# A change to a kernel

A Trainium2 kernel in raw Bass. Each change is traced through the code before it is run; then its result is given, and at the end why.

## The inputs

From the reference program:

~~~python
kernel_name = 'mk_gnn_preln_d2_gnn_r16_1deaf7'
~~~

The reference program's inputs, by name, type and shape:

~~~text
x: float32 [6250, 256]
src: int32 [100000]
dst: int32 [100000]
L0_gnn_Wp1: float32 [256, 256]
L0_gnn_bp1: float32 [256]
L0_gnn_Wm1: float32 [256, 512]
L0_gnn_bm1: float32 [256]
L0_gnn_Wm2: float32 [256, 512]
L0_gnn_bm2: float32 [256]
L0_gnn_Wm3: float32 [256, 512]
L0_gnn_bm3: float32 [256]
L0_gnn_ln2_g: float32 [256]
L0_gnn_ln2_b: float32 [256]
L0_gnn_ln3_g: float32 [256]
L0_gnn_ln3_b: float32 [256]
L1_gnn_Wq: float32 [256, 256]
L1_gnn_bq: float32 [256]
L1_gnn_Wk: float32 [256, 256]
L1_gnn_bk: float32 [256]
L1_gnn_Wv: float32 [256, 256]
L1_gnn_bv: float32 [256]
L1_gnn_Wo: float32 [256, 256]
L1_gnn_bo: float32 [256]
~~~

## The kernel

This version passes the check below. Parts that the changes do not touch are left out, as marked.

~~~python
from contextlib import ExitStack
import concourse.bass as bass
from concourse import mybir
F32, BF16, I32, I16 = mybir.dt.float32, mybir.dt.bfloat16, mybir.dt.int32, mybir.dt.int16
ALU, ACT, AX = mybir.AluOpType, mybir.ActivationFunctionType, mybir.AxisListType
P = 128
D = 256
KC = D // P
HEADS = 8
HD = D // HEADS
EPS = 1e-5
NEG = -1e30
# ... lines 13 to 15 left out
STATE = ACC + HEADS
SLOT = 4
R = 3
UN = 7
J = 9
C = 3
STEPS = J // C
T = 3
UB = 3
W = 1024
COLS = W.bit_length() - 1
LEVELS = COLS + P.bit_length() - 1
NODES = 8192
class Count:
    def __init__(self, sem, start=0):
        self.sem, self.base = sem, start
    def of(self, i, u, per=UN):
        return self.base + (i * per + (u + 1))
    def close(self, n):
        self.base += n
class Chain:
    def __init__(self, eng, sem):
        self.eng, self.sem, self.base = eng, sem, 0
# ... lines 39 to 42 left out
    def link(self, ins):
        self.eng.wait_ge(self.sem, self.inc(ins))
# ... lines 45 to 61 left out
def gnn_kernel(nc, x, src, dst, wp1, bp1, wm1, bm1, wm2, bm2, wm3, bm3, g2, b2, g3, b3,
               wq, bq, wk, bk, wv, bv, wo, bo, out):
    N, E = x.shape[0], src.shape[0]
    NT = -(-N // P)
    NT = -(-NT // UN) * UN
    TAIL = N - (NT - 1) * P
    NB = -(-(-(-E // P)) // J)
    NB = -(-NB // UB) * UB
# ... lines 70 to 92 left out
    def rows(v, n=P):
        return bass.AP(tensor=v.tensor, offset=v.offset, ap=[[0, n], [1, v.shape[0]]])
    with ExitStack() as top:
# ... lines 96 to 101 left out
        def sem(name):
            return top.enter_context(nc.semaphore(name))
        X = sb(top, "X", [P, NT, D])
# ... lines 105 to 109 left out
        ident = sb(top, "ident", [P, P])
        node_ix = sb(top, "node_ix", [P, NT], I32)
        node_ix2 = sb(top, "node_ix2", [P, NT], I32)
        fix_ix = sb(top, "fix_ix", [P, C], I32)
        row_fix_ix = sb(top, "row_fix_ix", [P, R], I32)
        flag = sb(top, "flag", [P, C])
# ... lines 116 to 127 left out
        trio = top.enter_context(nc.psum_tensor("trio", [P, 3 * 512], F32))
        wide = top.enter_context(nc.psum_tensor("wide", [P, 3 * 512], F32))
        tail = top.enter_context(nc.psum_tensor("tail", [P, 2 * 512], F32))
        bank = [t[:, n * 512:(n + 1) * 512] for t in (trio, wide) for n in range(3)] + [tail[:, n * 512:(n + 1) * 512] for n in range(2)]
        bank = bank[0:3] + [bank[6]] + bank[3:6] + [bank[7]]
# ... lines 133 to 135 left out
        s_misc = Count(sem("s_misc"))
        s_misc2 = Count(sem("s_misc2"))
        c_stat, c_sd, c_norm, c_h, c_T, c_hT, c_mm, c_y, c_z, c_out, c_ix = (
            Count(sem(n), UN) for n in ("c_stat", "c_sd", "c_norm", "c_h", "c_T", "c_hT", "c_mm", "c_y", "c_z",
                                    "c_out", "c_ix"))
        c_keep = Count(sem("c_keep"), UN)
        counts = (c_stat, c_sd, c_norm, c_h, c_T, c_hT, c_mm, c_y, c_z, c_out, c_ix, c_keep)
        s_gat = [Count(sem(f"s_gat{u}")) for u in range(UN)]
        s_cur = [Count(sem(f"s_cur{u}")) for u in range(UN)]
        s_st = [Count(sem(f"s_st{u}")) for u in range(UN)]
        s_put = [sem(f"s_put{u}") for u in range(UN)]
        s_tile = [Count(sem(f"s_tile{b}")) for b in range(UB)]
        s_eg = [Count(sem(f"s_eg{b}")) for b in range(UB)]
        s_last = [Count(sem(f"s_last{j}")) for j in range(STEPS)]
        s_hs = [Count(sem(f"s_hs{b}")) for b in range(UB)]
        c_eix, c_taken, c_batch, c_w, c_e = (Count(sem(n)) for n in ("c_eix", "c_taken", "c_batch", "c_w", "c_e"))
        c_fold, c_state = Count(sem("c_fold")), Count(sem("c_state"))
# ... lines 153 to 159 stand in the diff
        def ring(stack, name, width=D):
            return sb(stack, name, [P, UN, width])
        def hold(eng, who, sem, value):
            eng.wait_ge(sem, value)
            eng.sem_inc(s_held[who], 1)
        TURNED = (0, 1, 0, 1, 0, 1, 0)
        PRODUCT = (0, 1, 2, 0, 1, 2, 1)
        def prior(u, ring):
# ... lines 168 to 173 stand in the diff
            return bank[3 + 2 * PRODUCT[u]][:, :]
# ... lines 175 to 181 stand in the diff
                self.weights = weights
                self.zrow = sb(st, "zrow", [1, D + STATE])
                self.pad2 = sb(st, "pad2", [1, 2], I32)
            def pool(self, g):
                zrow, pad2 = self.zrow, self.pad2
                g.memset(X[:, NT - 1, :], 0.0).then_inc(s_const, 1)
                g.memset(eps[:, :], EPS).then_inc(s_const, 1)
                g.memset(ident[:, :], 0.0).then_inc(s_const, 1)
# ... lines 190 to 195 stand in the diff
                g.memset(pad2[:, :], PAD).then_inc(s_const, 1)
                g.memset(row_node[:, :], PAD).then_inc(s_const, 1)
                g.memset(ones[:, :], 1.0).then_inc(s_const, 1)
                g.wait_ge(s_const, 10)
                g.memset(zrow[:, D + D:D + ACC], 1.0).then_inc(s_const, 1)
                whole = (P - 1) // 16 * 16
                for dest, v in ((src_ix, src), (dst_ix, dst)):
                    for first, last in ((0, whole), (whole, P - 1)):
                        g.dma_start(dest[first:last, 0:CH], v[first * CH:last * CH].rearrange("(p j) -> p j", j=CH)).then_inc(s_lists, 16)
# ... lines 205 to 218 stand in the diff
                sp.dma_start(ahist[NOROW:NOROW + 1, :], self.zrow[:, D:D + STATE]).then_inc(s_load, 16)
                for w, keys in keys_of.items():
                    sp.dma_start(keys[0:1].rearrange("(a b) -> a b", a=1), self.pad2[:, 0:1]).then_inc(s_load, 16)
                    sp.dma_start(keys[P * w + 1:P * w + 2].rearrange("(a b) -> a b", a=1), self.pad2[:, 1:2]).then_inc(s_load, 16)
# ... lines 223 to 229 stand in the diff
                parts, start = [], 0
                for size in (CH + 2, CH + 2, CH + 1, CH, CH):
                    parts.append(space[:, start:start + size])
# ... lines 233 to 240 left out
            def pool(self, g):
                g.iota(self.jpi[:, :], [[1, self.chains], [self.chains, self.CH // self.chains]], base=0, channel_multiplier=0).then_inc(s_const, 1)
                g.iota(self.first_i[:, :], [[0, 1]], base=0, channel_multiplier=self.CH).then_inc(s_const, 1)
# ... lines 244 to 248 left out
            def vector(self, v):
# ... lines 250 to 266 left out
                chain.link(v.tensor_reduce(end[:, :], chained(jp[:, :]), AX.X, ALU.min))
# ... lines 268 to 272 left out
            def close(self):
                s_misc2.close(32)
        def norm_stages(v, a, of_y):
# ... lines 276 to 288 left out
            def sqrt(i, u):
                a.wait_ge(c_stat.sem, c_stat.of(i, u))
                a.activation(sd[:, u:u + 1], mv[:, u, 1:2], ACT.Sqrt, bias=eps[:, 0:1]).then_inc(c_sd.sem, 1)
# ... lines 292 to 297 stand in the diff
                def _(v):
                    stats, recip, _ = norm_stages(v, None, lambda i, u: X[:, i * UN + u, :])
                    def arrived(i, u):
# ... lines 301 to 316 left out
                def _(a):
# ... lines 318 to 320 left out
                    def relu(i, u):
                        a.wait_ge(c_norm.sem, c_norm.of(i, u))
                        a.wait_ge(c_T.sem, c_T.of(i - 1, u))
                        a.activation(h[:, u, :], X[:, i * UN + u, :], ACT.Relu, bias=nmr[:, bass.ds(i * UN + u, 1)],
                                     scale=rstd[:, bass.ds(i * UN + u, 1)]).then_inc(c_h.sem, 1)
# ... lines 326 to 340 stand in the diff
                        pe.wait_ge(c_out.sem, c_out.of(i, prior(u, PRODUCT)))
                        for w, place in weights:
                            for k in range(KC):
                                m = pe.matmul(place(u), hT[:, u, k * P:(k + 1) * P], w(k), start=(k == 0), stop=(k == KC - 1))
# ... lines 345 to 363 left out
                if stores:
                    @blk.sync
                    def _(sp):
                        if start:
                            for c in counts:
                                sp.sem_inc(c.sem, UN)
                            start.rows(sp, 0)
# ... lines 371 to 386 left out
            for c in (c_stat, c_sd, c_norm, c_h, c_T, c_hT, c_mm, c_out):
# ... lines 388 to 390 left out
        def max_pass(G, side, tiles, carry, marks=None):
            state = bank[3][:, 0:2 * D].rearrange("p (c f) -> p c f", c=2)
            state2 = bank[6][:, D:2 * D]
            with block() as blk:
                @blk.gpsimd
                def _(g):
# ... lines 397 to 399 left out
                    def gather(i, b):
                        g.wait_ge(c_eix.sem, c_eix.of(i, b, UB))
                        g.wait_ge(s_hs[b].sem, s_hs[b].base + i * 16)
                        for k in range(J):
# ... lines 404 to 409 stand in the diff
                        if n < NB:
                            v.tensor_copy(ix[:, b, 0:J].rearrange("p (j c) -> p c j", c=C),
                                          src_ix[:, 0:CH].rearrange("p (c s) -> p c s", c=C)[:, :, n * STEPS:(n + 1) * STEPS]).then_inc(c_eix.sem, 1)
# ... lines 413 to 417 left out
                    v.memset(G[UB - 1][:, J - C:J, :], 0.0).then_inc(c_fold.sem, 2)
                    def fold(k):
                        def stage(i, b):
                            n, (j, c) = i * UB + b, divmod(k, C)
                            step = n * STEPS + j
                            if n == NB - 1:
                                if c == 0:
                                    v.wait_ge(s_last[j].sem, s_last[j].base + 16 * C)
# ... lines 426 to 429 left out
                            at = c * (CH // C) + step
# ... lines 431 to 434 left out
                            if k == 2 * C - 1:
                                place((b + 2) % UB, n + 2)
                        return stage
                    fillers, own = side.vector(v), {side.KEEP_AT: tiles.vector(v)}
                    stages = []
                    for k in range(J):
                        stages += [(0, fold(k))] + fillers.get(k, []) + own.get(k, [])
                    staged(v, NB, UB, stages)
                    v.wait_ge(s_hs[0].sem, s_hs[0].base + (NB // UB) * 16)
# ... lines 444 to 449 stand in the diff
                        marks.sync(sp)
                    side.sync(sp)
                    def store(i, b):
                        if i * UB + b == NB - 1:
                            for j in range(STEPS):
                                sp.wait_ge(c_fold.sem, c_fold.base + 2 + 2 * (STEPS * (NB - 1) + j + 1))
                                sp.dma_start(hist_p[:, (NB - 1) * J + j * C:(NB - 1) * J + (j + 1) * C, :], G[b][:, j * C:(j + 1) * C, :]).then_inc(s_hs[b].sem, 16)
                            return
                        sp.wait_ge(c_fold.sem, c_fold.base + 2 + 2 * STEPS * (i * UB + b + 1))
                        sp.dma_start(hist_p[:, bass.ds((i * UB + b) * J, J), :], G[b][:, :, :]).then_inc(s_hs[b].sem, 16)
                    staged(sp, NB, UB, tiles.sync(sp) + [(0, store)])
                    side.last_sync(sp)
                    for b in range(UB):
                        sp.wait_ge(s_hs[b].sem, s_hs[b].base + (NB // UB + (STEPS - 1) * (b == UB - 1)) * 16)
                @blk.tensor
                def _(pe):
                    staged(pe, NB, UB, side.tensor(pe, *tiles.tensor(pe)))
                    carry.tensor(pe)
                @blk.scalar
                def _(a):
                    def keep_state(step):
                        n, j = divmod(step, STEPS)
                        of = G[n % UB][:, j * C:(j + 1) * C, :]
                        a.wait_ge(c_fold.sem, c_fold.base + 2 * step + 3)
                        a.activation(state, of[:, 0:2, :], ACT.Copy).then_inc(c_state.sem, 1)
                        a.wait_ge(c_fold.sem, c_fold.base + 2 * step + 4)
                        a.activation(state2, of[:, 2, :], ACT.Copy).then_inc(c_state.sem, 1)
                    def keep_step(j):
                        def stage(i, b):
                            step = (i * UB + b) * STEPS + j
                            if step < NB * STEPS - 1:
                                keep_state(step)
                        return stage
                    fill, evac = tiles.scalar(a)
                    keep_state(-1)
                    staged(a, NB, UB, [(0, keep_step(0))] + side.scalar(a, evac) + fill + [(0, keep_step(j)) for j in range(1, STEPS)])
            c_eix.close(NB)
            c_fold.close(2 * NB * STEPS + 2)
            c_state.close(2 * NB * STEPS)
            for b in range(UB):
                s_eg[b].close((NB // UB - (b == UB - 1)) * 16 * J)
                s_hs[b].close((NB // UB + (STEPS - 1) * (b == UB - 1)) * 16)
            for c in s_last:
                c.close(16 * C)
# ... lines 494 to 498 left out
        class LayerInput:
# ... lines 500 to 510 left out
            def scalar(self, a):
# ... lines 512 to 515 left out
                def evac(i, b):
                    a.wait_ge(c_T.sem, c_T.of(i, b, UB))
                    a.activation(self.hT[:, :], self.turned, ACT.Copy).then_inc(c_hT.sem, 1)
# ... lines 519 to 524 left out
            def tensor(self, pe):
# ... lines 526 to 534 left out
                def multiply(i, b):
                    pe.wait_ge(c_hT.sem, c_hT.of(i, b, UB))
# ... lines 537 to 540 left out
            def close(self):
                for c in (c_T, c_hT, c_mm, c_keep):
                    c.close(NT)
                if self.from_x:
                    c_h.close(NT)
                else:
                    for b in range(UB):
                        s_tile[b].close(len(range(b, NT, UB)) * 16)
        def is_first(i, b, k=0, first=1):
            return isinstance(i, int) and i * UB + b < first and k == 0
        def times(i, b, per, k=None):
            return i * (UB * per) + (b * per + (per if k is None else k))
        class Sort:
# ... lines 554 to 562 left out
                self.before = sb(st, "before", [NT, P, 2])
# ... lines 564 to 671 left out
            def make_perm(self, v, m):
                if 0 <= m < self.perm.shape[1]:
                    first = m < LEVELS - COLS
# ... lines 675 to 717 left out
        class Degrees:
# ... lines 719 to 766 left out
            def vector(self, v):
                def make(to, key, width, j):
                    def stage(i, b):
# ... lines 770 to 773 left out
                        v.wait_ge(c_state.sem, c_state.base + 2 * (n * STEPS + j) + 2)
# ... lines 775 to 784 left out
                found = self.find(v)
# ... lines 786 to 798 left out
            def swap_counts(self, pe):
                pe.wait_ge(self.sort.perms, self.sort.perms_all)
                pe.wait_ge(s_dve.sem, s_dve.base + 1)
                pe.matmul(self.sums, self.sort.perm[:, self.LOW.bit_length() - 1, :], self.f_sums, start=True, stop=True).then_inc(s_pe.sem, 1)
            def sum_up(self, pe):
                pe.wait_ge(s_dve.sem, s_dve.base + 2)
# ... lines 805 to 808 left out
            def turn_ranks(self, pe):
                pe.wait_ge(s_dve.sem, s_dve.base + 3)
# ... lines 811 to 813 left out
            def copy_counts(self, v):
                v.wait_ge(self.mm, self.BATCHES)
                chain.link(v.tensor_copy(self.f_sums, self.sums))
                v.sem_inc(s_dve.sem, 1)
                yield
            def own_rows(self, v):
# ... lines 820 to 838 left out
                v.sem_inc(s_dve.sem, 1)
                yield
            def place_nodes(self, v):
# ... lines 842 to 906 left out
                v.sem_inc(s_dve.sem, 1)
                yield
                yield from divide(v, rows_upto[:, :], RP, end_row[:, :], end_col[:, :], self.f_ti, self.f_has)
            def keep_ranks(self, v):
                v.wait_ge(s_pe.sem, s_pe.base + 3)
                chain.link(v.tensor_copy(self.sort.before[:, :, :].rearrange("t p k -> t k p"), self.turned.rearrange("t (k p) -> t k p", k=2)))
                v.sem_inc(s_dve.sem, 1)
                yield
            def pool(self, g):
                return lambda i, b: None
            def sync(self, sp):
                pass
            def last_sync(self, sp):
                before = self.sort.before
                sp.wait_ge(s_dve.sem, s_dve.base + 4)
# ... lines 922 to 941 left out
            def close(self):
                s_dve.close(4)
                s_pe.close(3)
# ... lines 945 to 954 left out
            def pool(self, g):
                return lambda i, b: None
# ... lines 957 to 964 left out
            def close(self):
                pass
        class Spread:
            KEEP_AT = 7
            LOOK, FIND, TAKE, BEGIN = 1, 4, 7, 14
            def __init__(self, st, sort, fresh):
# ... lines 971 to 975 left out
                self.first = sb(st, "first", [P, 2])
                self.own_i, self.own, self.at = sb(st, "own_i", [P, 1], I32), sb(st, "own", [P, 1]), sb(st, "at", [P, 1], I32)
                self.value, self.iota = trio[:, 0:SL], wide[:, 0:SL]
                self.looked, self.found, self.stored, self.taken = (sem("spread_" + n) for n in ("looked", "found", "stored", "taken"))
# ... lines 980 to 993 left out
            def pool(self, g):
                def stage(i, b):
                    n = i * UB + b
                    if n == self.LOOK:
                        g.wait_ge(self.sort.table, 16)
                        g.indirect_dma_start(self.first[:, :], None, before_row, bass.IndirectOffsetOnAxis(row_node[:, 0:1], 0)).then_inc(self.looked, 16)
                    if n == self.TAKE:
                        g.wait_ge(self.stored, 16)
                        g.wait_ge(self.found, 1)
                        g.indirect_dma_start(self.window[:, :], None, in_order, bass.IndirectOffsetOnAxis(self.at[:, 0:1], 0)).then_inc(self.taken, 16)
                return stage
            def vector(self, v):
                def find(i, b):
                    if i * UB + b == self.FIND:
                        v.wait_ge(self.looked, 16)
                        v.wait_ge(chain.sem, self.need)
                        v.tensor_tensor(self.at[:, :], self.first[:, 0:1], self.own[:, :], ALU.add).then_inc(self.found, 1)
# ... lines 1011 to 1089 left out
            def close(self):
                pass
        class RowNodes:
            def __init__(self, space):
# ... lines 1094 to 1100 left out
                self.made, self.mm = Count(sem("node_made"), 0), Count(sem("node_mm"), 0)
# ... lines 1102 to 1104 left out
            def pool(self, g):
                g.iota(self.ti, [[1, RP]], base=0, channel_multiplier=0).then_inc(s_const, 1)
# ... lines 1107 to 1119 left out
            def tensor(self, pe):
                def count(i, u):
                    pe.wait_ge(self.made.sem, self.made.base + (i * (UN * 3) + (u + 1) * 3))
                    first = isinstance(i, int) and i * UN + u == 0
# ... lines 1124 to 1130 left out
        def pass_flags(v, flags, made, chains):
            return v.tensor_tensor(made.rearrange("p (n c) -> p n c", c=chains), ident[:, :, None].to_broadcast([P, P, chains]),
                                   flags[:, None, :].to_broadcast([P, P, chains]), ALU.mult)
        class Carry:
            def __init__(self, G, blocked, first):
                self.G, self.blocked, self.first, self.all = G, blocked, first, P * C
                room = G[0][:, :, :].rearrange("p k f -> p (k f)")
                self.last = G[UB - 1][:, J - C:J, :]
                self.made = room[:, 0:self.all]
                self.scanned = room[:, self.all:(1 + KC) * self.all].rearrange("p (k n) -> p k n", k=KC)
                self.found = room[:, (1 + KC) * self.all:(1 + KC) * self.all + C * D].rearrange("p (c f) -> p c f", c=C)
                self.carried = wide.rearrange("p (c x) -> p c x", c=C)[:, :, 0:D]
                self.m0 = s_misc.base
            def chains_of(self, ap):
                return ap.rearrange("p (n c) -> p c n", c=C)
            def tensor(self, pe):
                pe.wait_ge(s_carry.sem, s_carry.base + 1)
                for k in range(KC):
                    for c in range(C):
                        t = pe.transpose(self.chains_of(bank[k][:, 0:self.all])[:, c, :], self.last[:, c, k * P:(k + 1) * P], ident[:, :])
                t.then_inc(s_turned.sem, 1)
                if self.first:
                    pe.matmul(bank[7][:, 0:self.all], ones[:, :], self.made, start=True, stop=True).then_inc(s_turned.sem, 1)
                pe.wait_ge(s_carry.sem, s_carry.base + 2)
                for c in range(C):
                    for k in range(KC):
                        t = pe.transpose(self.carried[:, c, k * P:(k + 1) * P], self.chains_of(self.scanned[:, k, :])[:, c, :], ident[:, :])
                t.then_inc(s_turned.sem, 1)
            def prepare(self, v):
                chain.link(v.memset(self.scanned[:, :, 0:1], NEG))
                if self.first:
                    chain.link(pass_flags(v, flag, self.made, C))
            def scan(self, v):
                v.wait_ge(s_turned.sem, s_turned.base + 1 + self.first)
                if self.first:
                    chain.link(v.tensor_scalar(self.blocked[:, :], bank[7][:, 0:self.all], NEG, None, ALU.mult))
                for k in range(KC):
                    chain.inc(v.tensor_tensor_scan(self.scanned[:, k, 1:self.all], self.blocked[:, 0:self.all - 1], bank[k][:, 0:self.all - 1], NEG, ALU.add, ALU.max))
                v.wait_ge(chain.sem, chain.base)
                v.sem_inc(s_carry.sem, 1)
# ... lines 1171 to 1194 stand in the diff
            def _(g):
# ... lines 1196 to 1202 stand in the diff
                    g.indirect_dma_start(pool[:, u, 0:width], None, table, bass.IndirectOffsetOnAxis(rows_of[:, t:t + 1], 0)).then_inc(s_gat[u].sem, 16)
                staged(g, NT, UN, [(0, gather)])
        class Ahead:
            FIRST, EVERY = 20, 3
            def __init__(self, sort):
                self.given = [x[:, :].rearrange("p (k n) -> p k n", k=KC)[:, :, 0:D] for x in sort.full]
                self.bias = [x[:, 0:D] for x in sort.half]
                self.loads = [(self.given[0], chunks(wq)), (self.given[1], chunks(wk)), (w_kv[:, :, D:KV], chunks(wv)),
                              (self.bias[0], rows(bq)), (self.bias[1], rows(bk)), (v_kv[:, D:KV], rows(bv))]
# ... lines 1212 to 1220 left out
            def scalar(self, a):
                def move(to, given, scale):
                    def stage(i, u):
                        a.wait_ge(s_misc2.sem, self.loaded)
                        a.activation(to.rearrange("p (h d) -> p h d", h=HEADS), given.rearrange("p (d h) -> p h d", h=HEADS), ACT.Copy, scale=scale)
                    return stage
                return [(self.FIRST + self.EVERY * n, move(*m), 1) for n, m in enumerate(self.moves)]
            def close(self):
                s_misc2.close(16 * len(self.loads))
        def combine(G, U, w, gain, bias, to_table, carry, beside=None, ahead=None):
            residual = gain is not None
            with scope() as st, block() as blk:
                hT, o, pool = (ring(st, n) for n in ("hT", "o", "pool"))
# ... lines 1234 to 1237 left out
                node_gathers(blk, pool, hist, D, node_ix, carry, nodes)
                final = c_out if residual else c_z
                store_at = 11 if residual else 7
                def turned(u):
                    return bank[PRODUCT[u]][:, 0:D]
                def small(u):
                    return bank[3 + PRODUCT[u]][:, 0:D]
                @blk.vector
                def _(v):
# ... lines 1247 to 1253 stand in the diff
                        if residual:
                            v.wait_ge(s_cur[u].sem, s_cur[u].base + (i * 16 + 16))
                            v.scalar_tensor_tensor(out=y[:, u, :], in0=small(u), scalar=0.0, in1=cur[:, u, :],
                                                   op0=ALU.max, op1=ALU.add).then_inc(c_y.sem, 1)
                        else:
                            v.tensor_tensor(y[:, u, :], small(u), U[:, i * UN + u, :], ALU.add).then_inc(c_y.sem, 1)
# ... lines 1260 to 1262 left out
                    def scale(i, u):
# ... lines 1264 to 1269 left out
                        else:
                            v.tensor_tensor(X[:, i * UN + u, :], o[:, u, :], X[:, i * UN + u, :], ALU.add).then_inc(c_out.sem, 1)
                    stages = [(5, join)]
# ... lines 1273 to 1280 left out
                def _(a):
                    _, _, sqrt = norm_stages(None, a, None)
                    def evac(i, u):
                        a.wait_ge(c_T.sem, c_T.of(i, u))
                        a.wait_ge(c_mm.sem, c_mm.of(i - 1, u))
                        a.activation(hT[:, u, :], turned(u), ACT.Copy).then_inc(c_hT.sem, 1)
# ... lines 1287 to 1303 left out
                def _(pe):
                    def turn(i, u):
                        pe.wait_ge(s_gat[u].sem, s_gat[u].base + (i * 16 + 16))
                        pe.wait_ge(c_hT.sem, c_hT.of(i, prior(u, PRODUCT)))
                        for k in range(KC):
                            t = pe.transpose(turned(u)[:, k * P:(k + 1) * P], pool[:, u, k * P:(k + 1) * P], ident[:, :])
                        t.then_inc(c_T.sem, 1)
                    def multiply(i, u):
                        pe.wait_ge(c_hT.sem, c_hT.of(i, u))
                        pe.wait_ge(c_y.sem, c_y.of(i, prior(u, PRODUCT)))
                        if residual:
                            pe.matmul(small(u), ident[:, :], U[:, i * UN + u, :], start=True, stop=False)
                        for k in range(KC):
                            m = pe.matmul(small(u), hT[:, u, k * P:(k + 1) * P], w[:, k, :], start=(k == 0 and not residual), stop=(k == KC - 1))
                        m.then_inc(c_mm.sem, 1)
                    staged(pe, NT, UN, [(2, turn), (4, multiply)] + (nodes.tensor(pe) if nodes else []))
                if residual or to_table:
                    @blk.sync
                    def _(sp):
                        def load(i, u):
                            sp.wait_ge(c_y.sem, c_y.of(i - 1, u))
                            sp.dma_start(cur[:, u, :], tab_t[bass.ds(i * UN + u, 1), :, :].rearrange("a p f -> p (a f)")).then_inc(s_cur[u].sem, 16)
# ... lines 1326 to 1332 stand in the diff
                            for u in range(UN):
                                sp.wait_ge(s_st[u].sem, s_st[u].base + NT // UN * 16)
            if ahead:
                ahead.close()
            for c in (c_T, c_hT, c_mm, c_y, c_z):
                c.close(NT)
            carry.close()
# ... lines 1340 to 1346 left out
        def attention_pass(st, state, empty):
# ... lines 1348 to 1363 left out
            wts = [bank[6][:, b * 128:b * 128 + (SLOT + 1) * R * HEADS].rearrange("p (e r h) -> p e r h", r=R, h=HEADS) for b in range(UB)]
            held = tail[:, 0:R * ACC].rearrange("p (r f) -> p r f", f=ACC)
            HALF = SLOT * R // 2
            first = trio[:, 0:HALF * D].rearrange("p (k f) -> p k f", f=D)
# ... lines 1368 to 1373 left out
            with block() as blk:
# ... lines 1375 to 1396 left out
                def _(v):
# ... lines 1398 to 1450 left out
                        keep("before", n, v.tensor_tensor(s[:, SLOT, :, :], state[(b - 1) % UB][:, :, ACC:STATE],
                                                          reset_of[:, :, n:n + 1].to_broadcast([P, R, HEADS]), ALU.add))
# ... lines 1453 to 1481 left out
                    def top(i, b):
                        n = i * UB + b
                        waits("row_max", n)
                        v.wait_ge(s_hs[b].sem, s_hs[b].base + i * 16)
# ... lines 1486 to 1496 left out
                def _(a):
                    def bring(i, b):
# ... lines 1499 to 1504 left out
                        a.activation(query, qs[i % QB][:, :, 0, :], ACT.Copy).then_inc(c_query, 1)
# ... lines 1506 to 1510 left out
                def _(sp):
                    def store(i, b):
                        sp.wait_ge(c_batch.sem, c_batch.of(i, b, UB))
                        sp.dma_start(ahist_p[:, bass.ds((i * UB + b) * R, R), :], state[b][:, :, :]).then_inc(s_hs[b].sem, 16)
                    staged(sp, NBA, UB, [(0, store)])
                    for b in range(UB):
                        sp.wait_ge(s_hs[b].sem, s_hs[b].base + (NBA // UB) * 16)
# ... lines 1518 to 1523 left out
        def carry_attention(state):
            last = state[UB - 1]
            G8 = P // HEADS
            ALL = P * R
            with ExitStack() as st, block() as blk:
# ... lines 1529 to 1533 left out
                found = sb(st, "found", [P, R, STATE])
# ... lines 1535 to 1537 left out
                turned = [bank[k][:, 0:ALL] for k in range(4)]
                made, blocked = sb(st, "made", [P, ALL]), sb(st, "blocked", [P, ALL])
                carried = wide.rearrange("p (r x) -> p r x", r=R)
                m0 = s_misc.base
# ... lines 1542 to 1544 left out
                def _(pe):
                    pe.wait_ge(s_dve.sem, s_dve.base + 1)
# ... lines 1547 to 1551 left out
                    pe.matmul(bank[7][:, 0:ALL], ones[:, :], made[:, :], start=True, stop=True).then_inc(s_pe.sem, 1)
                    pe.wait_ge(s_dve.sem, s_dve.base + 3)
# ... lines 1554 to 1558 left out
                def _(a):
                    a.wait_ge(s_dve.sem, s_dve.base + 2)
                    a.activation(ar[:, :, :], ar[:, :, :], ACT.Exp).then_inc(c_e.sem, 1)
                    a.wait_ge(s_dve.sem, s_dve.base + 4)
                    a.activation(e2[:, :, :, :], e2[:, :, :, :], ACT.Exp).then_inc(c_e.sem, 1)
                @blk.vector
                def _(v):
# ... lines 1566 to 1570 left out
                    v.sem_inc(s_dve.sem, 1)
# ... lines 1572 to 1579 left out
                    v.sem_inc(s_dve.sem, 1)
# ... lines 1581 to 1585 left out
                    v.sem_inc(s_dve.sem, 1)
                    v.wait_ge(s_pe.sem, s_pe.base + 2)
                    v.wait_ge(s_misc.sem, m0 + 16 * R)
# ... lines 1589 to 1592 left out
                    v.sem_inc(s_dve.sem, 1)
# ... lines 1594 to 1599 left out
                    chain.link(v.tensor_tensor(by_head(add[:, :, :]), by_head(carried[:, :, 0:ACC]), factor(1), ALU.mult))
                    chain.link(v.tensor_tensor(found[:, :, 0:ACC], found[:, :, 0:ACC], add[:, :, :], ALU.add))
                    v.sem_inc(s_dve.sem, 1)
                @blk.gpsimd
                def _(g):
                    g.wait_ge(s_dve.sem, s_dve.base + 1)
                    for r in range(R):
                        g.indirect_dma_start(found[:, r, :], None, ahist, bass.IndirectOffsetOnAxis(row_fix_ix[:, r:r + 1], 0),
                                             bounds_check=NOROW - 1, oob_is_err=False).then_inc(s_misc.sem, 16)
                    g.wait_ge(s_dve.sem, s_dve.base + 5)
                    for r in range(R):
                        g.indirect_dma_start(ahist, bass.IndirectOffsetOnAxis(row_fix_ix[:, r:r + 1], 0), found[:, r, :], None,
                                             bounds_check=NOROW - 1, oob_is_err=False).then_inc(s_misc.sem, 16)
                    g.wait_ge(s_misc.sem, m0 + 32 * R)
            s_pe.close(2)
            s_dve.close(5)
            c_e.close(2)
            s_misc.close(32 * R)
        def finish(w, bias):
            with ExitStack() as st, block() as blk:
                rz = sb(st, "rz", [P, UN, HEADS])
                h, hT, o, pool = ring(st, "h"), ring(st, "hT"), ring(st, "o"), ring(st, "pool", STATE)
                node_gathers(blk, pool, ahist, STATE, node_ix2)
                @blk.vector
                def _(v):
# ... lines 1625 to 1632 left out
                    def join(i, u):
                        v.wait_ge(c_mm.sem, c_mm.of(i, u))
                        v.wait_ge(s_st[u].sem, s_st[u].base + i * 16)
                        at = chain.inc(v.tensor_tensor(o[:, u, :], ps_small(u), bias[:, :], ALU.add))
                        yield
                        v.wait_ge(chain.sem, at)
                        v.tensor_tensor(o[:, u, :], o[:, u, :], X[:, i * UN + u, :], ALU.add).then_inc(c_out.sem, 1)
                    staged(v, NT, UN, [(3, divide), (7, join)])
                @blk.scalar
                def _(a):
# ... lines 1643 to 1657 stand in the diff
                        pe.wait_ge(c_out.sem, c_out.of(i, prior(u, PRODUCT)))
                        for k in range(KC):
                            m = pe.matmul(ps_small(u), hT[:, u, k * P:(k + 1) * P], w[:, k, :], start=(k == 0), stop=(k == KC - 1))
                        m.then_inc(c_mm.sem, 1)
                    staged(pe, NT, UN, [(4, turn), (6, multiply)])
                @blk.sync
                def _(sp):
# ... lines 1665 to 1669 left out
                    sp.dma_start(out[(NT - 1) * P:N, :], o[0:TAIL, UN - 1, :]).then_inc(s_st[UN - 1].sem, 16)
# ... lines 1671 to 1673 left out
        def all_loaded():
            with block() as blk:
                @blk.sync
                def _(sp):
                    sp.wait_ge(s_load, load_base[0])
                    sp.wait_ge(s_lists, (6 + 13) * 16)
        def chunks(w):
            return w.rearrange("(k p) n -> p k n", p=P)
        weights = sb(top, "weights", [P, 6 * KC * D + 7 * D])
        FREED = 4 * KC * D + D
        def parts_of(start, *sizes):
            parts = []
            for size in sizes:
                parts.append(weights[:, start:start + size])
# ... lines 1688 to 1698 left out
        next_queries = weights[:, 0:R * T * D].rearrange("p (r t f) -> p r t f", r=R, t=T)
        assert KC * D + KC * KV + D + KV <= FREED and R * T * D <= FREED
        with scope() as l0:
# ... lines 1702 to 1720 left out
            with scope() as g:
                G = [sb(g, f"G{b}", [P, J, D]) for b in range(UB)]
# ... lines 1723 to 1725 left out
                with scope() as c:
                    degrees = Degrees(c, sort)
                    marks = Marks(c, dst_ix, CH, reset, fix_ix, flag, degrees.hot[:, :].bitcast(F32), C)
                    carry = Carry(G, blocked, 1)
                    max_pass(G, degrees, LayerInput(c, w_m1a, v_m1, True), carry, marks)
                combine(G, U, w_m1b, None, None, True, carry, RowNodes(G[1][:, :, :].rearrange("p k f -> p (k f)").bitcast(BF16)))
                with scope() as c:
                    carry = Carry(G, blocked, 0)
                    max_pass(G, Sorting(sort), LayerInput(c, w_m2a, v_m2, False), carry)
                combine(G, U, w_m2b, v_g2, v_b2, True, carry)
                with scope() as c:
                    row_marks = Marks(c, row_node, RP, row_reset, row_fix_ix, row_flag, sort.perm[:, :, :].rearrange("p m f -> p (m f)"), R)
                    carry = Carry(G, blocked, 0)
# ... lines 1739 to 1789 left out
~~~

## The check

Each version is built for the chip and then run in the instruction-level simulator with its race detector on. The run must end, and the outputs must be finite and agree with the reference within bounds. A version can fail by a data race, a semaphore race, a deadlock, NaN or inf, wrong values, a read of memory that it has not written, or a refusal by the build. The simulator fills memory that was never written with NaN and refuses most reads of bytes that still belong to an earlier tile.

## Change 1, to the kernel above

~~~diff
--- before.py
+++ after.py
@@ -153,7 +153,7 @@
         s_held = {"vector": sem("s_held_v"), "pool": sem("s_held_p")}
         s_pe = Count(sem("s_pe"))
         s_dve = Count(sem("s_dve"))
-        s_carry, s_turned = Count(sem("s_carry")), Count(sem("s_turned"))
+        s_carry, s_turned, s_joined = Count(sem("s_carry")), Count(sem("s_turned")), Count(sem("s_joined"))
         chain = Chain(nc.vector, sem("chain"))
         def block():
             return nc.Block()
@@ -168,6 +168,8 @@
             return next(v for v in range(u - 1, u - UN - 1, -1) if ring[v % UN] == ring[u])
         def ps_T(u):
             return bank[TURNED[u]][:, 0:D]
+        def ps_T3(u):
+            return bank[(0, 1, 3)[PRODUCT[u]]][:, 0:D]
         def ps_small(u):
             return bank[2 + 2 * PRODUCT[u]][:, 0:D]
         def ps_wide(u):
@@ -175,7 +177,7 @@
         ones = sb(top, "ones", [P, P])
         keys_of = {w: nc.dram_tensor(f"keys{w}", [P * w + 2], I32, kind="Internal").ap() for w in (CH, RP)}
         s_rows = [sem(f"s_rows{c}") for c in range(NT // UN)]
-        s_lists = sem("s_lists")
+        s_lists, s_tail = sem("s_lists"), sem("s_tail")
         loads = 6
         class Start:
             def __init__(self, st, weights):
@@ -190,6 +192,8 @@
                 g.wait_ge(s_const, 3)
                 g.affine_select(out=ident[:, :], in_=ident[:, :], compare_op=ALU.not_equal, fill=1.0,
                                 base=0, pattern=[[-1, P]], channel_multiplier=1).then_inc(s_const, 1)
+                for c in range(1, NT // UN):
+                    self.rows(g, c)
                 g.memset(src_ix[:, :], PAD).then_inc(s_const, 1)
                 g.memset(dst_ix[:, :], PAD).then_inc(s_const, 1)
                 g.memset(zrow[:, :], 0.0).then_inc(s_const, 1)
@@ -205,14 +209,12 @@
                     g.dma_start(dest[P - 1:P, 0:LASTE], v[(P - 1) * CH:E].rearrange("(p j) -> p j", p=1)).then_inc(s_lists, 16)
                 for dest, source in self.weights:
                     g.dma_start(dest, source).then_inc(s_lists, 16)
-            def rows(self, sp, c):
+            def rows(self, eng, c):
                 tiles = min(UN, NT - 1 - c * UN)
-                sp.dma_start(X[:, c * UN:c * UN + tiles, :], x[c * UN * P:(c * UN + tiles) * P, :].rearrange("(t p) f -> p t f", p=P)).then_inc(s_rows[c], 16)
+                eng.dma_start(X[:, c * UN:c * UN + tiles, :], x[c * UN * P:(c * UN + tiles) * P, :].rearrange("(t p) f -> p t f", p=P)).then_inc(s_rows[c], 16)
             def sync(self, sp):
-                for c in range(1, NT // UN):
-                    self.rows(sp, c)
                 sp.wait_ge(s_const, 1)
-                sp.dma_start(X[0:TAIL, NT - 1, :], x[(NT - 1) * P:N, :]).then_inc(s_rows[NT // UN - 1], 16)
+                sp.dma_start(X[0:TAIL, NT - 1, :], x[(NT - 1) * P:N, :]).then_inc(s_tail, 16)
             def small(self, sp):
                 sp.wait_ge(s_const, 11)
                 sp.dma_start(hist[EMPTY:EMPTY + 1, :], self.zrow[:, 0:D]).then_inc(s_load, 16)
@@ -223,7 +225,9 @@
             def await_rows(self, v, t):
                 if t % UN == 0:
                     c = t // UN
-                    v.wait_ge(s_rows[c], 16 if c < NT // UN - 1 else 32)
+                    v.wait_ge(s_rows[c], 16)
+                if t == NT - 1:
+                    v.wait_ge(s_tail, 16)
         class Marks:
             def __init__(self, st, order, CH, reset, fix, flag, space, chains):
                 self.order, self.CH, self.reset, self.fix, self.flag, self.chains = order, CH, reset, fix, flag, chains
@@ -292,6 +296,7 @@
             return stats, recip, sqrt
         def project(weights, emit, stores, store_sp, per_out, now, later, beside=None, scatter=None, start=None):
             loaded = s_misc2.base + 16 * len(now)
+            turned, banks = (ps_T3, PRODUCT) if len(weights) == 1 else (ps_T, TURNED)
             with scope() as st, block() as blk:
                 h, hT = ring(st, "h"), ring(st, "hT")
                 @blk.vector
@@ -326,15 +331,15 @@
                     def evac(i, u):
                         a.wait_ge(c_T.sem, c_T.of(i, u))
                         a.wait_ge(c_mm.sem, c_mm.of(i - 1, u))
-                        a.activation(hT[:, u, :], ps_T(u), ACT.Copy).then_inc(c_hT.sem, 1)
+                        a.activation(hT[:, u, :], turned(u), ACT.Copy).then_inc(c_hT.sem, 1)
                     staged(a, NT, UN, [(1, sqrt), (3, relu), (5, evac)])
                 @blk.tensor
                 def _(pe):
                     def turn(i, u):
                         pe.wait_ge(c_h.sem, c_h.of(i, u))
-                        pe.wait_ge(c_hT.sem, c_hT.of(i, prior(u, TURNED)))
+                        pe.wait_ge(c_hT.sem, c_hT.of(i, prior(u, banks)))
                         for k in range(KC):
-                            t = pe.transpose(ps_T(u)[:, k * P:(k + 1) * P], h[:, u, k * P:(k + 1) * P], ident[:, :])
+                            t = pe.transpose(turned(u)[:, k * P:(k + 1) * P], h[:, u, k * P:(k + 1) * P], ident[:, :])
                         t.then_inc(c_T.sem, 1)
                     def multiply(i, u):
                         pe.wait_ge(c_hT.sem, c_hT.of(i, u))
@@ -404,6 +409,9 @@
                             landed = s_last[k // C] if i * UB + b == NB - 1 else s_eg[b]
                             g.indirect_dma_start(G[b][:, k, :], None, tab, bass.IndirectOffsetOnAxis(ix[:, b, k:k + 1], 0)).then_inc(landed.sem, 16)
                     staged(g, NB, UB, [(0, gather), (0, side.pool(g))])
+                    for b in range(UB):
+                        g.wait_ge(s_hs[b].sem, s_hs[b].base + (NB // UB + (STEPS - 1) * (b == UB - 1)) * 16)
+                    carry.pool(g)
                 @blk.vector
                 def _(v):
                     def place(b, n):
@@ -444,6 +452,7 @@
                     carry.prepare(v)
                     v.sem_inc(s_carry.sem, 1)
                     carry.scan(v)
+                    carry.join(v)
                 @blk.sync
                 def _(sp):
                     if marks:
@@ -1171,24 +1180,22 @@
             def pass_closed(self):
                 s_turned.close(2 + self.first)
                 s_carry.close(2)
+                s_joined.close(1)
             def join(self, v):
-                v.wait_ge(s_turned.sem, s_turned.base)
+                v.wait_ge(s_turned.sem, s_turned.base + 2 + self.first)
                 v.wait_ge(s_misc.sem, self.m0 + 16 * C)
-                chain.link(v.tensor_tensor(self.found, self.carried, self.found, ALU.max))
-                v.sem_inc(s_dve.sem, 1)
+                v.tensor_tensor(self.found, self.carried, self.found, ALU.max).then_inc(s_joined.sem, 1)
             def pool(self, g):
                 for c in range(C):
                     g.indirect_dma_start(self.found[:, c, :], None, hist, bass.IndirectOffsetOnAxis(fix_ix[:, c:c + 1], 0),
                                          bounds_check=EMPTY - 1, oob_is_err=False).then_inc(s_misc.sem, 16)
-                g.wait_ge(s_dve.sem, s_dve.base + 1)
+                g.wait_ge(s_joined.sem, s_joined.base + 1)
                 for c in range(C):
                     g.indirect_dma_start(hist, bass.IndirectOffsetOnAxis(fix_ix[:, c:c + 1], 0), self.found[:, c, :], None,
                                          bounds_check=EMPTY - 1, oob_is_err=False).then_inc(s_misc.sem, 16)
+            def scattered(self, g):
                 g.wait_ge(s_misc.sem, self.m0 + 32 * C)
-            def found_landed(self, sp):
-                sp.wait_ge(s_misc.sem, self.m0 + 16 * C)
             def close(self):
-                s_dve.close(1)
                 s_misc.close(32 * C)
         def node_gathers(blk, pool, table, width, rows_of, carry=None, nodes=None):
             @blk.gpsimd
@@ -1196,7 +1203,7 @@
                 if nodes:
                     nodes.pool(g)
                 if carry:
-                    carry.pool(g)
+                    carry.scattered(g)
                 def gather(i, u):
                     t = i * UN + u
                     g.wait_ge(c_T.sem, c_T.of(i - 1, u))
@@ -1247,7 +1254,6 @@
                     stats, recip, _ = norm_stages(v, None, lambda i, u: y[:, u, :])
                     if nodes:
                         nodes.start(v)
-                    carry.join(v)
                     def join(i, u):
                         v.wait_ge(c_mm.sem, c_mm.of(i, u))
                         v.wait_ge(c_z.sem, c_z.of(i - 1, u))
@@ -1326,7 +1332,6 @@
                         def store(i, u):
                             sp.wait_ge(final.sem, final.of(i, u))
                             sp.dma_start(tab_t[bass.ds(i * UN + u, 1), :, :].rearrange("a p f -> p (a f)"), o[:, u, :]).then_inc(s_st[u].sem, 16)
-                        carry.found_landed(sp)
                         staged(sp, NT, UN, ([(0, load)] if residual else []) + ([(store_at, store)] if to_table else [])
                                + ([(UN, ahead.sync(sp), 1)] if ahead else []))
                         if to_table:
@@ -1643,15 +1648,15 @@
                     def evac(i, u):
                         a.wait_ge(c_T.sem, c_T.of(i, u))
                         a.wait_ge(c_mm.sem, c_mm.of(i - 1, u))
-                        a.activation(hT[:, u, :], ps_T(u), ACT.Copy).then_inc(c_hT.sem, 1)
+                        a.activation(hT[:, u, :], ps_T3(u), ACT.Copy).then_inc(c_hT.sem, 1)
                     staged(a, NT, UN, [(5, evac)])
                 @blk.tensor
                 def _(pe):
                     def turn(i, u):
                         pe.wait_ge(c_h.sem, c_h.of(i, u))
-                        pe.wait_ge(c_hT.sem, c_hT.of(i, prior(u, TURNED)))
+                        pe.wait_ge(c_hT.sem, c_hT.of(i, prior(u, PRODUCT)))
                         for k in range(KC):
-                            t = pe.transpose(ps_T(u)[:, k * P:(k + 1) * P], h[:, u, k * P:(k + 1) * P], ident[:, :])
+                            t = pe.transpose(ps_T3(u)[:, k * P:(k + 1) * P], h[:, u, k * P:(k + 1) * P], ident[:, :])
                         t.then_inc(c_T.sem, 1)
                     def multiply(i, u):
                         pe.wait_ge(c_hT.sem, c_hT.of(i, u))
~~~

### Trace

1. Hunks in order.
- `s_joined` is added.
- `ps_T3` puts turned tiles in bank 0, 1 or 3 by `PRODUCT`.
- `s_tail` is added.
- `Start.pool` issues the row loads for c ≥ 1, and `Start.sync` keeps only the last tile, now on `s_tail`.
- `await_rows` waits 16 per chunk, plus `s_tail` at `NT - 1`.
- `project` picks `ps_T3`/`PRODUCT` when it has one weight.
- `max_pass` gains `s_hs` waits and `carry.pool(g)` on gpsimd, and `carry.join(v)` on vector.
- `Carry` trades `s_dve` for `s_joined`, splits off `scattered`, and loses `found_landed`.
- `node_gathers` calls `scattered`; `combine` loses its join and its sync wait.
- `finish` uses `ps_T3` and `PRODUCT`.

2. Bank numbers. After the reorder, banks 0-2 are `trio`, 3 is the first half of `tail`, 4-6 are `wide`, and 7 is the second half of `tail`. `ps_T3` uses 0, 1, 3. `ps_small` uses 2 + 2·{0,1,2} = 2, 4, 6. `ps_wide` uses 3, 5, 7. A one-weight project whose place is `ps_wide` would put turned data and product both in bank 3. The call sites of `project` are left out, so which place goes with one weight is not shown. `finish` multiplies into `ps_small(u)`, so its banks are disjoint: 0, 1, 3 against 2, 4, 6. Whether a `beside` helper writes bank 3 during a one-weight project is also left out.

3. Reuse of the three turned banks. `PRODUCT` is (0,1,2,0,1,2,1). `prior` gives u=0 → -4 (slot 3 of the trip before), u=1 → -1 (slot 6), u=2 → -2 (slot 5), u=3 → 0, u=4 → 1, u=5 → 2, u=6 → 4. With `of(i, u) = base + 7i + u + 1`, turn (i,0) waits base + 7i - 3, which is the evacuation of (i-1,3), the last user of bank 0. Turn (i,6) waits base + 7i + 5, the evacuation of (i,4) in bank 1. Slots 4 and 6 both hold bank 1, with 6 followed by the next trip's slot 1, which waits base + 7i, that is slot 6. The first trip reads below the start base of `UN` = 7: 7 - 3 = 4, already met by the initial increments. ScalarE is strict FIFO, so the count names the evacuation. Writer and reader never share a bank at once.

4. Does the looser wait endanger `h` or `hT`? `relu` waits `c_T.of(i - 1, u)` before rewriting `h[:, u]`, and `evac` waits `c_mm.of(i - 1, u)` before rewriting `hT[:, u]`. Both are per slot and do not rest on the old two-bank wait. Each transpose writes 2·128 fp32 columns, 1 KiB, inside one 2 KiB bank.

5. Row loads. gpsimd issues rows 1 to NT/7 - 1 after the `affine_select`. The last chunk has `min(7, NT - 1 - c*7)` = 6 tiles, so it never meets `X[:, NT - 1]`. That tile is zeroed by the first memset, and sync waits `s_const` ≥ 1 before its DMA into partitions 0 to TAIL-1. Each `s_rows[c]` now receives one DMA of 16, chunk 0 from `start.rows(sp, 0)`. The wait of 16 is therefore the full count everywhere, and the tail's 16 is alone on `s_tail`. A shared sum of 32 is no longer needed.

6. Is `await_rows` reached with t = NT - 1? The caller `arrived` is left out. The method itself tests `t % UN == 0`, which only makes sense if it is handed every t. Given that, vector waits `s_tail` before the statistics of the last tile, and the zeroed partitions are ordered through sync's `s_const` wait. ScalarE reads X only after `c_norm`. The row DMA is an ordinary fp32 copy with 128 partitions outermost, with no cast or transpose, legal on the Pool queue.

7. When may gpsimd write `found`? `found` is columns 3·384 = 1152 to 1920 of G[0]; `made` is 0 to 384 and `scanned` 384 to 1152. The region overlaps steps 4 to 7 of G[0], which includes the state handed on from its last step (columns 1536 up). gpsimd first waits all three `s_hs`. For b=2 there are NB/3 - 1 ordinary stores and 3 final ones, NB/3 + 2, matching `NB // UB + (STEPS - 1)`. The last of those waits `c_fold.base + 2 + 2*STEPS*NB`, so every fold has completed, G[0] is stored, and every row of `hist` written here has landed. ScalarE's copies from G[0] feed the later folds through `c_state`. The fold's own wait is in left-out lines, though carry's memset of G[0] on vector rests on the same chain.

8. Is `fix_ix` ready in the first pass? `Marks` receives it and works within this same `max_pass`, so the old block boundary no longer separates writer from reader. Its vector body and call place are partly left out. Its scratch is `degrees.hot`, which `Degrees` fills during the folds, and `reset` is an input to the folds. Both put the marks ahead of the folds on vector, and the printed ops are in `chain.link`, which waits for each. Folds then lead through `c_fold`, sync and `s_hs` to gpsimd. This ordering is inferred, the strongest remaining doubt after step 2. The later passes leave `fix_ix` alone: the third has `row_fix_ix`.

9. The join. `carry.tensor` makes one increment after the first transposes, one more when `first`, and one after the carried transposes: 3 for the first pass, 2 later. `join` waits `s_turned.base + 2 + self.first`, before `pass_closed` moves the base. Then it waits `m0 + 16*C` = m0 + 48, all three gathers, with no scatter yet issued. The op takes one PSUM operand (`carried`) and one SBUF operand, allowed for VectorE. `carried` spans banks 4-6. ScalarE's `state2` sits in bank 6, but its last write is for step NB·STEPS - 2, consumed before the last fold.

10. Scatter and deadlock. gpsimd waits `s_joined.base + 1`, raised by the tensor_tensor's own completion, so found is written before the scatters read it. The cycle test: vector waits gpsimd, gpsimd waits sync's stores, those wait folds; PE waits `s_carry` 1 and 2, raised before `join`. Sync does not wait on the carry. The chain ends.

11. After the pass. gpsimd's own code in the pass ends without a wait for the scatters. In `combine` gpsimd runs `nodes.pool` first, but `RowNodes` lies in G[1], apart from `found` in G[0]. `scattered` waits m0 + 96 before any gather of `hist`. G[0] is next written in the next pass. `s_misc` closes 32·C in `close`, before the next `Carry` takes `m0`; `s_dve` loses both its increment and its `close(1)`, so its base agrees. `found_landed` guarded a gather that `join` now waits for within the earlier block.

12. Weighing. No printed line gives a fault. The riskiest new access is the gather into `found` in G[0], closed by `g.wait_ge(s_hs[b].sem, ...)` together with the last store's `c_fold` wait. Doubt remains over bank 3 in one-weight projects and over `fix_ix`, both in left-out lines; a fault there would be a race. The forecast is a pass.

Verdict before the run: it passes the check (chance of passing: 77 in 100).

### Result

The version passed the check. It also gave the right result on a Trainium2 chip.

## Why change 1 passed

A near version failed with a data race:

~~~text
RaceCondition: Single-core race (core 0)
READ(G0_1) without proper synchronization with prior op WRITE(G0_1) that updates s_misc to 16, but this READ only waited on s_misc >= 0. Both are SDMA packets (numbered per (queue, engine) ring, over the whole run, in the order their producers registered them): prior is packets on SWDGE queue 0 (qPoolDynamic) engines 0,1,2,3,4,5,6,7,8,9,10,11,12,13,14,15 (#808 on engine 0); current is packets on SWDGE queue 0 (qPoolDynamic) engines 0,1,2,3,4,5,6,7,8,9,10,11,12,13,14,15 (#811 on engine 0): same ring (engine 0), but no packet from #808 up to (not including) #811 carries DMB, and a bit on the lat [cut]
[cut]
~~~

From that version to this one:

~~~diff
--- before.py
+++ after.py
@@ -154,5 +154,5 @@
         s_pe = Count(sem("s_pe"))
         s_dve = Count(sem("s_dve"))
-        s_carry, s_turned = Count(sem("s_carry")), Count(sem("s_turned"))
+        s_carry, s_turned, s_joined = Count(sem("s_carry")), Count(sem("s_turned")), Count(sem("s_joined"))
         chain = Chain(nc.vector, sem("chain"))
         def block():
@@ -1181,14 +1181,14 @@
                 s_turned.close(2 + self.first)
                 s_carry.close(2)
-                s_dve.close(1)
+                s_joined.close(1)
             def join(self, v):
                 v.wait_ge(s_turned.sem, s_turned.base + 2 + self.first)
                 v.wait_ge(s_misc.sem, self.m0 + 16 * C)
-                v.tensor_tensor(self.found, self.carried, self.found, ALU.max).then_inc(s_dve.sem, 1)
+                v.tensor_tensor(self.found, self.carried, self.found, ALU.max).then_inc(s_joined.sem, 1)
             def pool(self, g):
                 for c in range(C):
                     g.indirect_dma_start(self.found[:, c, :], None, hist, bass.IndirectOffsetOnAxis(fix_ix[:, c:c + 1], 0),
                                          bounds_check=EMPTY - 1, oob_is_err=False).then_inc(s_misc.sem, 16)
-                g.wait_ge(s_dve.sem, s_dve.base + 1)
+                g.wait_ge(s_joined.sem, s_joined.base + 1)
                 for c in range(C):
                     g.indirect_dma_start(hist, bass.IndirectOffsetOnAxis(fix_ix[:, c:c + 1], 0), self.found[:, c, :], None,
~~~

The easiest break is between gathering into `self.found` and scattering it back, now both inside `max_pass`. gpsimd issues C = 3 gathers, then 3 scatters that read the same bytes. The DMA page says a DMA that reads what an earlier one wrote needs that one's completion semaphore; a shared queue does not order that read after that write.

The order runs through vector: `join` waits `self.m0 + 16 * C` and its own instruction raises `s_joined`. gpsimd then passes `g.wait_ge(s_joined.sem, s_joined.base + 1)`. Among the printed lines only `join` raises that semaphore, so the wait implies that the gathers landed and the maximum was written.

The near version used `s_dve` there. In the first pass `Degrees` runs in the same block and raises `s_dve` too, first in `copy_counts`; its `close` counts 4. So `s_dve.base + 1` could be met before `join`, and the scatter could start with no gather awaited. That fits the message: a read of `G0_1` (likely `G[0]`, where `found` lies) that waited only `s_misc >= 0`, against a prior write. #808 and #811 are likely a gather and a scatter. The deciding rule comes from the DMA page and the message; the shared count comes from the code. In the kernel before the change, `join` ran in `combine`, after the pass holding `Degrees`.

The trace in hindsight. The forecast was right. Step 10 decided it: the scatters wait for `join`'s own completion. It did not ask who else raises the semaphore, and step 11 treats `s_dve` only as a base that agrees, so the reason for a separate `s_joined` was missed.

Step 7 is false in "overlaps steps 4 to 7 of G[0]": columns 1152 to 1920 are row slots 4 to 7 of nine, in steps 1 and 2 of three. Step 9 is unsupported in "consumed before the last fold": a copy made at step NB·STEPS - 2 would serve the last step, and the reading lines are left out.

Step 4 is false in "Each transpose writes 2·128 fp32 columns": each writes 128, and a `turn` makes two. Step 11 is unsupported in "G[0] is next written in the next pass": `combine` takes `G`, and its lines 1234 to 1237 are left out.

Steps 2, 6, 7 and 8 also leaned on left-out lines. The passing runs show no failure from the bank 3 or `fix_ix` doubts.

To carry over. When a handshake moves into a block where other code runs, list every increment of its semaphore in that block; if another producer can meet the waited value first, the wait no longer proves that the gathers before a scatter have landed.
